# A change to a kernel

A Trainium2 kernel in raw Bass. Each change is traced through the code before it is run; then its result is given, and at the end why.

## The inputs

From the reference program:

~~~python
kernel_name = 'mk_adj_preln_d4_adj_r2_88bc3b'
~~~

The reference program's inputs, by name, type and shape:

~~~text
x: float32 [1354, 512]
adj: float32 [1354, 1354]
L1_gnn_adj_scaling_factor: float32 []
L1_gnn_weight: float32 [512, 512]
L1_gnn_wgt_alpha: float32 []
L1_gnn_act_alpha: float32 []
L1_gnn_act_alpha2: float32 []
L2_gnn_W1: float32 [512, 64]
L2_gnn_W2: float32 [64, 64]
L2_gnn_W3: float32 [512, 64]
L2_gnn_U1_0: float32 [512, 512]
L2_gnn_U1_1: float32 [512, 512]
L2_gnn_U2_0: float32 [512, 512]
L2_gnn_U2_1: float32 [512, 512]
L2_gnn_gamma: float32 [512]
L2_gnn_beta: float32 [512]
L3_gnn_W: float32 [8, 512, 64]
L3_gnn_a1: float32 [8, 64]
L3_gnn_a2: float32 [8, 64]
L3_gnn_W1: float32 [256, 512]
L3_gnn_b1: float32 [256]
L3_gnn_W2: float32 [128, 256]
L3_gnn_b2: float32 [128]
L3_gnn_W3: float32 [256, 128]
L3_gnn_b3: float32 [256]
L3_gnn_W4: float32 [512, 256]
L3_gnn_b4: float32 [512]
~~~

## The kernel

This version passes the check below. Parts that the changes do not touch are left out, as marked.

~~~python
import concourse.bass as bass
from concourse import mybir
F32 = mybir.dt.float32
BF16 = mybir.dt.bfloat16
ALU = mybir.AluOpType
ACT = mybir.ActivationFunctionType
AX_X = mybir.AxisListType.X
N, D, P = 1354, 512, 128
NT = -(-N // P)
NP = NT * P
DC = D // P
HEADS, HD, ATTN = 8, 64, 64
CHUNKS = [(0, 512), (512, 1024), (1024, N)]
# ... lines 14 to 21 stand in the diff
FAR = -1.0e30
ALPHA = 0.2
def build(nc, ins, out, spill, rows_dram):
    sem_names = """
# ... lines 26 to 46 stand in the diff
    def region(words):
        at[0] += words
        assert at[0] <= WORDS, at[0]
        return at[0] - words
    def view(off, words):
        return arena[:, off:off + words]
    def nodes(off):
        return view(off, NT * D).rearrange("p (t d) -> p t d", d=D)
    oF = [region(NT * D) for _ in range(4)]
    F = [nodes(o) for o in oF]
    oE = region(NT * NP)
    Smat = view(oE, NT * NP).rearrange("p (t n) -> p t n", n=NP)
    E = view(oE, NT * N).rearrange("p (t n) -> p t n", n=N)
    oU = region(4224) + 128
    scratch0 = view(oE + NT * N, N // 2).bitcast(BF16)
    U = view(oU, 2 * DC * D).rearrange("p (u c d) -> p u c d", u=2, c=DC)
    oST = region(2 * NP)
    ST = [view(oST + b * NP, NP) for b in range(2)]
    STk = [s.rearrange("p (k n) -> p k n", n=P) for s in ST]
    oPT = region(2 * NP)
    PT = [view(oPT + b * NP, NP) for b in range(2)]
    QKT = view(region(NP), NP)
    oXA = region(2 * D)
    XA = [view(oXA + b * D, D) for b in range(2)]
    oHT = region(2 * D)
    HT = [view(oHT + b * D, D) for b in range(2)]
    HTc = [h.rearrange("p (c n) -> p c n", n=P) for h in HT]
# ... lines 74 to 80 stand in the diff
    oQS = region(2 * P)
    QS = [view(oQS + b * P, P) for b in range(2)]
# ... lines 83 to 94 stand in the diff
    wq = view(oF[3], 1024).bitcast(BF16).rearrange("p (c d) -> p c d", d=D)
    XI = [view(oF[3] + 1024 + b * 256, 256).bitcast(BF16) for b in range(2)]
    XIT = [view(oF[3] + 1536 + b * 256, 256).bitcast(BF16) for b in range(2)]
    QT = [view(oF[3] + 2048 + b * 512, 512) for b in range(2)]
    SQ = [view(oF[3] + 3072 + b * 512, 512) for b in range(2)]
    w_raw = view(oU, 2048)
    w_cen = view(oU + 2048, 2048)
    w1t = view(oF[1], D)[0:ATTN, :]
    w2 = view(oF[1] + D, ATTN)[0:ATTN, :]
    stats = view(oQS, 6 * NT).rearrange("p (t s) -> p t s", s=6)
    lt = [view(oQS + 80 + i * NT, NT) for i in range(4)]
    A_PARTS = [[view(oF[3] + (2 * i + b) * NP // 2, NP // 2).bitcast(BF16) for b in range(2)] for i in range(3)]
# ... lines 107 to 129 left out
    sums = QKT[:, 0:N]
# ... lines 131 to 149 left out
    def tiles(body, after_two=None):
        def run(e):
            body(0, 0, 0)
            body(1, 1, 0)
            if after_two:
                after_two()
            with e.Fori(1, NT // 2) as p:
                body(2 * p, 0, p)
                body(2 * p + 1, 1, p)
            body(NT - 1, 0, NT // 2)
        return run
    def two_back(e, sem, t, base=0):
        if not isinstance(t, int) or t >= 2:
            e.wait_ge(sem, t + (base - 1))
    def ring_free(e, sem, h, k):
        if h * NT + k >= 4:
# ... lines 166 to 176 stand in the diff
        def _(e):
            def load_at_blocks(used, ends=None):
                def body(t, b, p):
                    two_back(e, S[used], t)
                    e.dma_start(ST[b], ins["adjT_blocks"][bass.ds(t, 1), :, :].rearrange("o p n -> (o p) n")).then_inc(S[f"at{b}_in"], 16)
                tiles(body, None if ends is None else lambda: end_stage(e, ends))(e)
            e.dma_start(w1t, ins["W1T"]).then_inc(S["attn_w_in"], 16)
            e.dma_start(w2, ins["L2_gnn_W2"]).then_inc(S["attn_w_in"], 16)
            e.dma_start(WQK[:, :, ATTN:], ins["L2_gnn_W3"].rearrange("(c p) m -> p c m", p=P)).then_inc(S["attn_w_in"], 16)
            e.dma_start(F[0], ins["x"].rearrange("(t p) d -> p t d", p=P)).then_inc(S["x_in"], 16)
# ... lines 187 to 197 left out
            load_at_blocks("p1_product")
            end_stage(e, 2)
            load_at_blocks("a_rest", 3)
            end_stage(e, 4)
            e.dma_start(spill.rearrange("(t p) d -> p t d", p=P), F[0]).then_inc(S["x_spilled"], 16)
            e.dma_start(U[:, 0], ins["L2_gnn_U1_0"].rearrange("(c p) d -> p c d", p=P)).then_inc(S["u_in"], 16)
            e.dma_start(U[:, 1], ins["L2_gnn_U1_1"].rearrange("(c p) d -> p c d", p=P)).then_inc(S["u_in"], 16)
            e.wait_ge(S["x_spilled"], 16)
# ... lines 206 to 219 stand in the diff
                e.dma_start(ST[b], ins["adj_rows"][bass.ds(t * P, P), :]).then_inc(S[f"row{b}_in"], 16)
                e.dma_start(PT[b], ins["adjT_rows"][bass.ds(t * P, P), :]).then_inc(S[f"row{b}_in"], 16)
            tiles(mask_rows, lambda: end_stage(e, 8))(e)
            end_stage(e, 9)
            e.dma_start(rows_dram[0:8, :], QKT[0:8, :]).then_inc(S["rows_out"], 16)
            e.wait_ge(S["rows_out"], 16)
            for b in range(2):
                e.dma_start(DB[b], rows_dram[b:b + 1, 0:N].to_broadcast([P, N])).then_inc(S[f"db{b}_in"], 16)
            with e.Fori(1, HEADS // 2) as p:
                for b in range(2):
                    e.wait_ge(S["dmax_kept"], 2 * p + b - 1)
                    e.dma_start(DB[b], rows_dram[bass.ds(2 * p + b, 1), 0:N].to_broadcast([P, N])).then_inc(S[f"db{b}_in"], 16)
# ... lines 232 to 258 left out
        def _(e):
            e.memset(ident, 0.0).then_inc(S["const_id0"], 1)
            e.memset(identb, 0.0).then_inc(S["const_id0"], 1)
            e.memset(ones, 1.0).then_inc(S["const_id0"], 1)
            e.wait_ge(S["const_id0"], 3)
            e.affine_select(out=ident, in_=ident, compare_op=ALU.not_equal, fill=1.0, base=0,
                            pattern=[[-1, P]], channel_multiplier=1).then_inc(S["const_ready"], 1)
            e.affine_select(out=identb, in_=identb, compare_op=ALU.not_equal, fill=1.0, base=0,
                            pattern=[[-1, P]], channel_multiplier=1).then_inc(S["const_ready"], 1)
            for i in range(2, 5):
                end_stage(e, i)
            def keep_h3(t, b, p):
# ... lines 271 to 298 stand in the diff
            for h in range(HEADS):
                for i, k in enumerate(BY_POOL):
                    e.wait_ge(S["t_ready"], h * len(BY_POOL) + (i + 1))
                    e.tensor_tensor(out=TP[k % 4], in0=TP[k % 4], in1=maskT[:, k, 0:N], op=ALU.add).then_inc(S["t_masked"], 1)
        @block.scalar
        def _(e):
            roots = [0]
            def root_of(width_, first=0):
                roots[0] += 1
                e.wait_ge(S["sqrt_in"], roots[0])
                e.activation(root[:, first:first + width_], rad[:, first:first + width_], ACT.Sqrt).then_inc(S["sqrt_out"], 1)
            e.wait_ge(S["w12_done"], 1)
            e.activation(WQK[:, :, 0:ATTN], ps[:, 7 * 512:7 * 512 + DC * ATTN].rearrange("p (c m) -> p c m", m=ATTN), ACT.Copy).then_inc(S["w12_kept"], 1)
            def norm_relu(ready, i):
                e.wait_ge(S["ln_affine"], i + 1)
                def body(t, b, p):
                    e.activation(F[1][:, t, :], F[0][:, t, :], ACT.Relu, scale=col(lna, t), bias=col(lnb, t)).then_inc(S[ready], 1)
# ... lines 316 to 329 left out
            tiles(norm_relu("h1_ready", 1))(e)
# ... lines 331 to 350 left out
            def keep_projections(t, b, p):
# ... lines 352 to 358 left out
                e.wait_ge(S["qk_done"], t + 1)
                e.activation(QKT[:, bass.ds(t * P, P)], bank(6 + b, P), ACT.Copy).then_inc(S["qk_kept"], 1)
            h3(0, 0)
            tiles(keep_projections)(e)
            end_stage(e, 5)
            def stage_q(s, t, b):
                two_back(e, S["logits"], t, NT * s)
                e.activation(QS[b][ATTN:, :], QKT[0:ATTN, bass.ds(t * P, P)], ACT.Copy).then_inc(S["q_staged"], 1)
            def softmax(s):
                def body(t, b, p):
                    if not isinstance(t, int) or t < NT - 1:
                        stage_q(s, t + 1, 1 - b)
# ... lines 371 to 446 stand in the diff
                two_back(e, S["x3_ready"], t)
                e.activation(XA[b], F[0][:, t, :], ACT.Identity, scale=col(lna, t), bias=col(lnb, t)).then_inc(S["y_ready"], 1)
            tiles(y_norm)(e)
            end_stage(e, 8)
            root_of(NT)
            e.wait_ge(S["ln_affine"], 5)
            def h4(t, b):
                two_back(e, S["h4_turned"], t)
                e.activation(XA[b], F[0][:, t, :], ACT.Relu, scale=col(lna, t), bias=col(lnb, t)).then_inc(S["h4_ready"], 1)
            def keep_wh(t, b, p):
                e.wait_ge(S["h4_turned"], t + 1)
# ... lines 458 to 489 left out
            def keep_head(h):
# ... lines 491 to 494 left out
                mine, other = slice(b * HD, (b + 1) * HD), slice((1 - b) * HD, (2 - b) * HD)
# ... lines 496 to 516 left out
        def _(e):
            chain = [0]
            roots = [0]
            def link(ins_):
                chain[0] += 1
                ins_.then_inc(S["link"], 1)
                e.wait_ge(S["link"], chain[0])
            def ts(out_, in_, s1, s2, op0, op1=None):
                if op1 is None:
                    return e.tensor_scalar(out_, in_, s1, None, op0)
                return e.tensor_scalar(out_, in_, s1, s2, op0, op1)
# ... lines 528 to 536 left out
            def layer_norm_stats(src):
                def body(t, b, p):
                    e.bn_stats(out=stats[:, t, :], in_=src[:, t, :]).then_inc(S["ln_stats"], 1)
                return body
# ... lines 541 to 550 left out
                e.scalar_tensor_tensor(out=lnb, in0=lt[0], scalar=-0.5, in1=lna, op0=ALU.mult, op1=ALU.mult).then_inc(S["ln_affine"], 1)
            def weight_spread():
# ... lines 553 to 555 left out
                e.scalar_tensor_tensor(out=w_raw, in0=w_cen, scalar=1.0, in1=w_cen, op0=ALU.mult, op1=ALU.mult,
                                       accum_out=small[:, 2:3]).then_inc(S["wsq_ready"], 1)
# ... lines 558 to 576 left out
            def sum_rows(t):
                b = t % 2
                e.wait_ge(S[f"row{b}_in"], 32 * (t // 2 + 1))
                e.scalar_tensor_tensor(out=Smat[:, t, :], in0=ST[b], scalar=0.0, in1=PT[b], op0=ALU.add, op1=ALU.add,
                                       accum_out=col(deg, t)).then_inc(S["deg_done"], 1)
# ... lines 582 to 658 left out
            tiles(add_p2)(e)
            end_stage(e, 4)
            layer_norm_columns(2)
            def keep_g0(t, b, p):
                e.wait_ge(S["g0_done"], t + 1)
                e.tensor_copy(F[2][:, t, :], bank(4 * b)).then_inc(S["g0_kept"], 1)
            tiles(keep_g0)(e)
            end_stage(e, 5)
            def row_max(s):
                def body(t, b, p):
# ... lines 669 to 721 stand in the diff
                e.wait_ge(S["pick0"], n + 1)
                e.tensor_tensor(out=Rem[b], in0=col(tau, t), in1=col(Fm, t), op=ALU.subtract).then_inc(S["pick1"], 1)
                e.scalar_tensor_tensor(out=Et, in0=Et, scalar=col(lo, t), in1=Et, op0=in_bracket, op1=ALU.mult).then_inc(S["pick1"], 1)
                e.wait_ge(S["pick1"], 2 * n + 2)
                e.tensor_tensor_scan(sc[:, 1:N + 1], Et, Pt, 0.0, ALU.add, ALU.subtract).then_inc(S["pick2"], 1)
                e.wait_ge(S["pick2"], n + 1)
                e.scalar_tensor_tensor(out=Et, in0=sc[:, 0:N], scalar=Rem[b], in1=Et, op0=ALU.is_lt, op1=ALU.mult).then_inc(S["pick3"], 1)
                e.wait_ge(S["pick3"], n + 1)
                e.scalar_tensor_tensor(out=Pt, in0=Pt, scalar=1.0, in1=Et, op0=ALU.mult, op1=ALU.max,
# ... lines 731 to 753 stand in the diff
                e.wait_ge(S["y_ready"], t + 1)
                e.tensor_tensor(out=XA[b], in0=XA[b], in1=gamma_b, op=ALU.mult).then_inc(S["y_a"], 1)
                e.wait_ge(S["y_a"], t + 1)
                e.wait_ge(S["x_beta"], t + 1)
                e.tensor_tensor(out=F[0][:, t, :], in0=XA[b], in1=F[1][:, t, :], op=ALU.add).then_inc(S["x3_ready"], 1)
                e.wait_ge(S["x3_ready"], t + 1)
                layer_norm_stats(F[0])(t, b, p)
            tiles(finish_y)(e)
            end_stage(e, 8)
            layer_norm_columns(4)
            e.wait_ge(S["wcat_in"], 48)
            def scores(t, b, p):
                e.wait_ge(S["wh_kept"], t + 1)
                if not isinstance(t, int) or t >= 1:
                    e.wait_ge(S["scores_kept"], 2 * t)
                for i, ab in enumerate((a1b, a2b)):
                    e.tensor_tensor(out=prod[i], in0=Wh[:, t, :], in1=ab, op=ALU.mult).then_inc(S["wh_prod"], 1)
                for i, dst in enumerate((es[:, t, :], ed[:, t, :])):
                    e.wait_ge(S["wh_prod"], 2 * t + i + 1)
                    e.tensor_reduce(out=dst, in_=prod[i].rearrange("p (h d) -> p h d", d=HD), op=ALU.add, axis=AX_X).then_inc(S["scores_kept"], 1)
                e.wait_ge(S[f"row{b}_in"], 32 * (p + 1 + (6, 5)[b]))
                ts(mneg[:, t, :], ST[b], 0.0, FAR, ALU.is_le, ALU.mult)
                ts(maskT[:, t, :], PT[b], 0.0, FAR, ALU.is_le, ALU.mult).then_inc(S["mask_done"], 1)
# ... lines 777 to 788 left out
                e.tensor_copy(Dm[:, :, bass.ds(h, 1)].rearrange("p t o -> p (t o)"), Dst[b]).then_inc(S["dmax_kept"], 1)
# ... lines 790 to 816 left out
                e.tensor_tensor(out=heads2, in0=heads2, in1=sums, op=ALU.mult).then_inc(S["ev_b"], 1)
# ... lines 818 to 824 left out
                e.scalar_tensor_tensor(out=dst, in0=neg, scalar=-1.0, in1=heads2, op0=ALU.add, op1=ALU.max).then_inc(S["enc_ready"], 1)
# ... lines 826 to 830 left out
                e.tensor_copy(low, AB[b][1]).then_inc(S["low_ready"], 1)
# ... lines 832 to 840 left out
                        e.tensor_tensor(out=T, in0=T, in1=maskT[:, k - 1, 0:N], op=ALU.add).then_inc(S["t_masked_own"], 1)
# ... lines 842 to 852 left out
                e.tensor_tensor(out=XA[b], in0=bank(6 + b), in1=b4b, op=ALU.add).then_inc(S["out_a"], 1)
                e.wait_ge(S["out_a"], t + 1)
                e.tensor_tensor(out=F[0][:, t, :], in0=XA[b], in1=F[0][:, t, :], op=ALU.add).then_inc(S["out_ready"], 1)
            tiles(finish)(e)
        @block.tensor
        def _(e):
            def product(acc, lhs, rhs, last_open=False):
                for k in range(NT):
                    last = e.matmul(acc, lhs[:, k, :], rhs[:, k, :], start=(k == 0), stop=(k == NT - 1 and not last_open))
                return last
            def adjacency_product(name, rhs, base_bank, loads_before, free, with_self):
                def body(t, b, p):
                    e.wait_ge(S[f"at{b}_in"], 16 * (loads_before[b] + p + 1))
                    two_back(e, S[free], t)
                    last = product(bank(base_bank + b), STk[b], rhs, with_self)
                    if with_self:
                        last = e.matmul(bank(base_bank + b), ident, rhs[:, t, :], start=False, stop=True)
                    last.then_inc(S[f"{name}_product"], 1)
                return body
# ... lines 872 to 911 left out
            def quantised_product(t, b, p):
                e.wait_ge(S["a_low"], t + 1)
                two_back(e, S["p2_added"], t)
                for i in range(3):
                    part = A_PARTS[i][b].rearrange("p (k n) -> p k n", n=P)
# ... lines 917 to 922 left out
            def project(acc, turned, weights):
                for c in range(DC):
                    last = e.matmul(acc, turned[:, c, :], weights[:, c, :], start=(c == 0), stop=(c == DC - 1))
                return last
            def turn(acc, tile):
                for c in range(DC):
                    last = e.transpose(acc[:, c * P:(c + 1) * P], tile[:, c * P:(c + 1) * P], ident)
                return last
            def h3(t, b, p):
# ... lines 932 to 934 left out
                e.wait_ge(S["h3_copied"], t + 1)
                two_back(e, S["g0_kept"], t)
                project(bank(4 * b), HTc[b], U[:, 0]).then_inc(S["g0_done"], 1)
                two_back(e, S["g1_kept"], t)
                project(bank(1 + 4 * b), HTc[b], U[:, 1]).then_inc(S["g1_done"], 1)
                two_back(e, S["qk_kept"], t)
                project(bank(6 + b, P), WQK, HTc[b]).then_inc(S["qk_done"], 1)
            tiles(h3)(e)
            end_stage(e, 5)
            def logits(s):
                def body(t, b, p):
# ... lines 946 to 998 stand in the diff
                e.wait_ge(S["h4_ready"], t + 1)
                two_back(e, S["h4_copied"], t)
                turn(bank(2 + b), XA[b]).then_inc(S["h4_turned"], 1)
                e.wait_ge(S["h4_copied"], t + 1)
                two_back(e, S["wh_kept"], t)
                project(bank(b), HTc[b], Wcat).then_inc(S["wh_done"], 1)
            tiles(wh)(e)
            e.wait_ge(S["scores_kept"], 2 * NT)
            for t in range(NT):
                last = e.transpose(ps[0:8, 4 * 512 + t * P:4 * 512 + (t + 1) * P], ed[:, t, :], ident)
            last.then_inc(S["ed_turned"], 1)
# ... lines 1010 to 1059 left out
def kernel(**inputs):
# ... lines 1061 to 1094 left out
    rows = nc.dram_tensor("score_rows", [24, NP], F32, kind="Internal").ap()
# ... lines 1096 to 1098 left out
~~~

## The check

Each version is built for the chip and then run in the instruction-level simulator with its race detector on. The run must end, and the outputs must be finite and agree with the reference within bounds. A version can fail by a data race, a semaphore race, a deadlock, NaN or inf, wrong values, a read of memory that it has not written, or a refusal by the build. The simulator fills memory that was never written with NaN and refuses most reads of bytes that still belong to an earlier tile.

## Change 1, to the kernel above

~~~diff
--- before.py
+++ after.py
@@ -14,8 +14,9 @@
 MAGIC = 1.5 * 2.0 ** 23
 ACT_LEVELS = 15.0
 WGT_LEVELS = 7.0
-GROUPS = ([(0, 3, 5), (5, 7, 8), (8, 10, NT)], [(0, 3, 5), (5, 9, NT)])
+EARLY_ROWS, OWN_ROWS, LATE_ROWS = range(0, 3), range(3, 9), range(9, NT)
 ROUNDS = 24
+PICK_AFTER = 20
 P_TOP = 0.9
 EPS = 1e-5
 EARLY = 7
@@ -26,21 +27,20 @@
         const_id0 const_ready x_in scal_in w_in attn_w_in wsum_ready wtot_done wsq_ready wtot2_done
         w12_done w12_kept sqrt_in sqrt_out link row0_in row1_in deg_done rsum_done l0_product
         l0_scaled l0_half at0_in at1_in p1_product p1_added a_high a_rest a_mid a_low p2_product
-        p2_added p3_product p3_scaled p3_added p4_product p4_scaled p4_added q_a q_b xi_ready
-        xi_turned xi_copied sup_done sup_a sup_b sup_c q_ready q_staged logits nmax exp_done
-        pt_turned pt_copied att_done ln_stats ln_affine h3_ready h3_kept h3_turned h3_copied g0_done
-        g1_done qk_done g0_kept g1_kept xa_ready xa_turned xa_copied xu_done xu_kept g2_done
-        qk2_done qk2_kept search_e search_s mid_ready act_sum rk_ready z_added qk_kept u_in
-        x_spilled pick0 pick1 pick2 pick3 keep_ready gam_in beta_in x_beta y_ready y_a x3_ready
-        x_back h4_ready h4_turned h4_copied wh_done wh_kept wh_prod scores_kept ed_turned ed_row
-        wcat_in mask_done rows_out db0_in db1_in dmax_step dmax_kept ab_ready ab_turned ab_rows
-        ab_out ab0_in ab1_in wh_staged low_ready t_ready t_own p_exp t_masked t_masked_own p_used h0_ready
-        h1_ready head_kept inverses ev_b ev_c ev_exp enc_ready mlp_in o1_done o1_kept o2_done
-        o2_kept o3_done o3_kept y4_done out_a out_ready out_stored
+        p2_added p3_product p3_added p4_product p4_added q_a q_b xi_ready xi_turned xi_copied
+        sup_done sup_a sup_b sup_c q_ready q_staged logits nmax exp_done pt_turned pt_copied
+        att_done ln_stats ln_affine h3_ready h3_kept h3_turned h3_copied g0_done g1_done qk_done
+        g0_kept g1_kept xa_ready xa_turned xa_copied xu_done xu_kept g2_done qk2_done qk2_kept
+        search_e search_s own_mid ctl mid_ready bracket_ready act_sum rk_ready g2_kept z_added
+        qk_kept u_in x_spilled pick0 pick1 pick2 pick3 keep_ready gam_in beta_in x_beta y_ready y_a
+        x3_ready x_back h4_ready h4_turned h4_copied wh_done wh_kept wh_prod scores_kept ed_turned
+        ed_row wcat_in mask_done rows_out db0_in db1_in dmax_step dmax_kept ab_ready ab_turned
+        ab_rows ab_out ab0_in ab1_in wh_staged low_ready t_ready t_own p_exp t_masked t_masked_own
+        p_used h0_ready h1_ready head_kept inverses ev_b ev_c ev_exp enc_ready mlp_in o1_done
+        o1_kept o2_done o2_kept o3_done o3_kept y4_done out_a out_ready out_stored
     """.split()
     S = {n: nc.alloc_semaphore(n) for n in sem_names}
-    STAGES = 11
-    stage = [nc.alloc_semaphore(f"stage{i}_ended") for i in range(STAGES)]
+    stage = {i: nc.alloc_semaphore(f"stage{i}_ended") for i in (2, 3, 4, 5, 7, 8, 9, 10)}
     WORDS = 53208
     arena = nc.alloc_sbuf_tensor("arena", [P, WORDS], F32)
     at = [0]
@@ -74,7 +74,6 @@
     ones = view(region(P), P)
     oL = region(3 * NT * HEADS)
     scratch1 = view(oHT + D, N // 2).bitcast(BF16)
-    SCRATCH = [scratch0, scratch1]
     ident = view(region(P), P)
     identb = view(region(P // 2), P // 2).bitcast(BF16)
     WQK = view(region(DC * P), DC * P).rearrange("p (c m) -> p c m", m=P)
@@ -83,12 +82,11 @@
     scal = view(region(8), 8)
     cols = [view(region(NT), NT) for _ in range(18)]
     (deg, dinv, rsum, rinv, lna, lnb, rad, root, nmax, Zs, tau, lo, hi, Fm, mid, ge, kept, rk) = cols
-    widths = view(region(ROUNDS + 1), ROUNDS + 1)
     small = view(region(16), 16)
     Dst = [view(region(NT), NT) for _ in range(2)]
     Rem = [view(region(1), 1) for _ in range(2)]
     ps = nc.alloc_psum_tensor("ps", [P, 8 * 512], F32)
-    act_scratch = ps[:, 1536:1536 + N]
+    OWN_SCRATCH = [ps[:, 1536:1536 + N], scratch0]
     bound, signs, base = deg, rsum, rad
     def bank(i, w=512):
         return ps[:, i * 512:i * 512 + w]
@@ -166,11 +164,23 @@
             e.wait_ge(sem, h * NT + k + 1 - (3 if k < 3 else 4))
     def head_bank(h, c):
         return bank((3 * h + c) % HEAD_BANKS)
+    def width(r):
+        return 2.0 ** -min(r + 1, ROUNDS)
     def col(c, t):
         return c[:, bass.ds(t, 1)]
     def end_stage(e, i):
         e.drain().then_inc(stage[i], 1)
         e.wait_ge(stage[i], 5)
+    TURNED = ([10, 14, 18, 27, 31, 35, 39, 43, 47], [6, 10, 14, 25, 29, 33, 37, 41, 45])
+    SCALED = [13, 18, 22, 31, 35, 39, 43, 47]
+    XA_TURNED = [16, 20, 29, 33, 37, 41, 45]
+    SCORES = [17, 21, 30, 34, 38, 42, 46]
+    G2_KEPT = [3, 5, 7, 9, 11, 13, 15, 17, 19, 21, 23]
+    P3_ADDED = list(range(1, NT + 1))
+    P4_ADDED = [(13 * t + 21) // 8 for t in range(NT)]
+    LEAD = (EARLY_ROWS, LATE_ROWS) * 2
+    ACT_SUMS = [2 * ROUNDS * sum(len(rows) for rows in LEAD[:n]) for n in range(4)]
+    MID_STEPS = [sum(1 + ROUNDS * len(rows) for rows in LEAD[:n]) for n in range(4)]
     block = nc.Block()
     with block:
         @block.sync
@@ -206,14 +216,16 @@
             load_at_blocks("p3_product", 5)
             e.dma_start(U[:, 0], ins["L2_gnn_U2_0"].rearrange("(c p) d -> p c d", p=P)).then_inc(S["u_in"], 16)
             e.dma_start(U[:, 1], ins["L2_gnn_U2_1"].rearrange("(c p) d -> p c d", p=P)).then_inc(S["u_in"], 16)
-            end_stage(e, 6)
+            e.wait_ge(S["att_done"], NT)
+            load_at_blocks("p4_product")
+            e.wait_ge(S["xu_done"], NT)
+            e.wait_ge(S["g2_done"], NT)
             e.dma_start(gamma_b, ins["gamma_b"]).then_inc(S["gam_in"], 16)
             e.dma_start(beta_b, ins["beta_b"]).then_inc(S["beta_in"], 16)
             e.dma_start(F[1], spill.rearrange("(t p) d -> p t d", p=P)).then_inc(S["x_back"], 16)
             e.dma_start(Wcat, ins["Wcat"].rearrange("(c p) m -> p c m", p=P)).then_inc(S["wcat_in"], 16)
             e.dma_start(a1b, ins["a1_b"]).then_inc(S["wcat_in"], 16)
             e.dma_start(a2b, ins["a2_b"]).then_inc(S["wcat_in"], 16)
-            load_at_blocks("p4_product")
             end_stage(e, 7)
             def mask_rows(t, b, p):
                 two_back(e, S["mask_done"], t)
@@ -271,28 +283,48 @@
                 e.wait_ge(S["h3_ready"], t + 1)
                 e.tensor_copy(F[1][:, t, :], XA[b]).then_inc(S["h3_kept"], 1)
             tiles(keep_h3)(e)
+            e.wait_ge(S["ln_affine"], 3)
             for b in range(2):
                 e.memset(PT[b][:, N:NP], 0.0)
+                e.memset(QS[b][0:ATTN, :], 0.0)
             end_stage(e, 5)
-            def add_g0(t, b, p):
-                e.wait_ge(S["p3_scaled"], t + 1)
-                e.tensor_tensor(out=F[2][:, t, :], in0=XA[b], in1=F[2][:, t, :], op=ALU.add).then_inc(S["p3_added"], 1)
-            tiles(add_g0)(e)
-            end_stage(e, 6)
+            ops = [0]
+            def step(ins_):
+                ops[0] += 1
+                ins_.then_inc(S["ctl"], 1)
+                e.wait_ge(S["ctl"], ops[0])
+            def steer(s, rows, g):
+                n = 2 * s + g
+                done = ACT_SUMS[n]
+                first = MID_STEPS[n]
+                mine = slice(rows[0], rows[-1] + 1)
+                step(e.tensor_scalar(tau[:, mine], Zs[:, mine], P_TOP, None, ALU.mult))
+                step(e.memset(base[:, mine], -0.5 - width(1)))
+                e.memset(mid[:, mine], -0.5).then_inc(S["mid_ready"], 1)
+                e.wait_ge(S["mid_ready"], first + 1)
+                for r in range(ROUNDS):
+                    for i, t in enumerate(rows):
+                        j = len(rows) * r + i
+                        c = slice(t, t + 1)
+                        e.wait_ge(S["act_sum"], done + 2 * j + 1)
+                        step(e.tensor_scalar(ge[:, c], signs[:, c], float(N), mid[:, c], ALU.add, ALU.mult))
+                        step(e.tensor_scalar(Fm[:, c], ge[:, c], 0.5, tau[:, c], ALU.mult, ALU.add))
+                        e.wait_ge(S["act_sum"], done + 2 * j + 2)
+                        step(e.tensor_scalar(ge[:, c], Fm[:, c], bound[:, c], width(r), ALU.is_ge, ALU.mult))
+                        e.tensor_tensor(out=mid[:, c], in0=ge[:, c], in1=base[:, c], op=ALU.add).then_inc(S["mid_ready"], 1)
+                        e.wait_ge(S["mid_ready"], first + 1 + j + 1)
+                        if r < ROUNDS - 1:
+                            step(e.tensor_scalar(base[:, c], mid[:, c], width(r + 2), None, ALU.subtract))
+                step(e.tensor_scalar(hi[:, mine], mid[:, mine], -1.0, None, ALU.mult))
+                e.tensor_scalar(lo[:, mine], hi[:, mine], 2.0 ** -ROUNDS, None, ALU.subtract).then_inc(S["bracket_ready"], 1)
+            for s in range(2):
+                e.wait_ge(S["exp_done"], NT * (s + 1))
+                steer(s, EARLY_ROWS, 0)
+                steer(s, LATE_ROWS, 1)
             e.wait_ge(S["beta_in"], 16)
             e.wait_ge(S["x_back"], 16)
-            def add_beta(t, b, p):
+            for t in range(NT):
                 e.tensor_tensor(out=F[1][:, t, :], in0=F[1][:, t, :], in1=beta_b, op=ALU.add).then_inc(S["x_beta"], 1)
-            tiles(add_beta)(e)
-            def add_z(t, b, p):
-                e.wait_ge(S["p4_scaled"], t + 1)
-                e.tensor_tensor(out=F[0][:, t, :], in0=XA[b], in1=F[0][:, t, :], op=ALU.add).then_inc(S["p4_added"], 1)
-            tiles(add_z)(e)
-            def add_attention(t, b, p):
-                e.wait_ge(S["xa_ready"], NT + t + 1)
-                e.tensor_tensor(out=F[0][:, t, :], in0=XA[b], in1=F[0][:, t, :], op=ALU.add).then_inc(S["z_added"], 1)
-            e.wait_ge(S["p4_added"], NT)
-            tiles(add_attention)(e)
             for i in (7, 8, 9, 10):
                 end_stage(e, i)
             e.memset(encT[:, :, N:NP], 0.0)
@@ -371,76 +403,79 @@
                     e.wait_ge(S["nmax"], NT * s + t + 1)
                     e.activation(E[:, t, :], ps[:, b * 1536:b * 1536 + N], ACT.Exp, bias=col(nmax, t), accum_out=col(Zs, t)).then_inc(S["exp_done"], 1)
                 return body
-            def halve(s, g, r):
-                n, (_, m, z) = s * len(GROUPS[0]) + g, GROUPS[s][g]
-                done = 2 * ROUNDS * sum(zz - mm for _, mm, zz in (GROUPS[0] + GROUPS[1])[:n])
-                e.wait_ge(S["mid_ready"], (ROUNDS + 1) * n + 1 + r)
-                for i, (func, sums) in enumerate(((ACT.Sign, signs), (ACT.Relu, bound))):
-                    for t in range(m, z):
-                        k = i * (z - m) + t - m
-                        if k:
-                            e.wait_ge(S["act_sum"], 2 * (z - m) * r + (done + k))
-                        e.activation(act_scratch, E[:, t, :], func, bias=mid[:, t:t + 1],
-                                     accum_out=sums[:, t:t + 1]).then_inc(S["act_sum"], 1)
-            def scale_product(s):
-                name = ("p3", "p4")[s]
-                def body(t, b, p):
-                    halve(s, 0, 2 * t)
-                    e.wait_ge(S[f"{name}_product"], t + 1)
-                    two_back(e, S[f"{name}_added"], t)
-                    e.activation(XA[b], bank(6 + b), ACT.Identity, scale=col(rinv, t)).then_inc(S[f"{name}_scaled"], 1)
-                    halve(s, 0, 2 * t + 1)
-                return body
+            def probe(s, rows, g, r, i):
+                n, t = 2 * s + g, rows[i]
+                j = len(rows) * r + i
+                done = ACT_SUMS[n] + 2 * j
+                e.wait_ge(S["mid_ready"], MID_STEPS[n] + 1 + max(0, j + 1 - len(rows)))
+                for k, (func, sums) in enumerate(((ACT.Sign, signs), (ACT.Relu, bound))):
+                    if done + k:
+                        e.wait_ge(S["act_sum"], done + k)
+                    e.activation(scratch1, E[:, t, :], func, bias=mid[:, t:t + 1],
+                                 accum_out=sums[:, t:t + 1]).then_inc(S["act_sum"], 1)
             def turned(s, t):
                 e.wait_ge(S["pt_turned"], NT * s + t + 1)
-                two_back(e, S["att_done"], t, NT * s)
+                if s or t >= 2:
+                    e.wait_ge(S["att_done"], NT * s + t - 1)
                 e.activation(ST[t % 2], ps[:, 0:NP], ACT.Copy).then_inc(S["pt_copied"], 1)
-            def attention_steps(s, t):
-                b = t % 2
-                def scaled():
-                    e.wait_ge(S["att_done"], NT * s + t + 1)
-                    e.wait_ge(S["rk_ready"], NT * s + t + 1)
-                    if s == 1:
-                        two_back(e, S["z_added"], t)
-                    e.activation(XA[b * s], bank(6), ACT.Identity, scale=col(rk, t)).then_inc(S["xa_ready"], 1)
-                def xa_turned():
-                    e.wait_ge(S["xa_turned"], t + 1)
-                    e.activation(HT[0], bank(7), ACT.Copy).then_inc(S["xa_copied"], 1)
-                def sums():
-                    e.wait_ge(S["xu_done"], t + 1)
-                    e.activation(F[0][:, t, :], bank(6), ACT.Copy).then_inc(S["xu_kept"], 1)
-                    e.wait_ge(S["g2_done"], t + 1)
-                    e.activation(F[3][:, t, :], bank(7), ACT.Copy)
-                def scores():
-                    e.wait_ge(S["qk2_done"], t + 1)
-                    e.activation(QKT[:, bass.ds(t * P, P)], bank(6, P), ACT.Copy).then_inc(S["qk2_kept"], 1)
-                def next_turned():
-                    if t + 1 not in [a for a, _, _ in GROUPS[s]] + [NT]:
-                        turned(s, t + 1)
-                if s:
-                    return [(.5, scaled), (.6, next_turned)]
-                return [(.4, scaled), (.45, xa_turned), (.5, next_turned), (.9, sums), (.95, scores)]
-            for s in range(2):
-                stage_q(s, 0, 0)
-                tiles(softmax(s))(e)
-                tiles(scale_product(s))(e)
-                halve(s, 0, ROUNDS - 2)
-                halve(s, 0, ROUNDS - 1)
-                e.wait_ge(S[("p3_added", "p4_added")[s]], NT)
-                for g, (a, m, z) in enumerate(GROUPS[s]):
-                    first = z - 3 if g + 1 < len(GROUPS[s]) else z
-                    turned(s, a)
-                    for t in range(a, first):
-                        for _, step in attention_steps(s, t):
-                            step()
-                    steps = [(int(ROUNDS * (t - first + part) / (z - first)), step)
-                             for t in range(first, z) for part, step in attention_steps(s, t)]
-                    for r in range(ROUNDS if steps else 0):
-                        halve(s, g + 1, r)
-                        for at_round, step in steps:
-                            if at_round == r:
-                                step()
-                end_stage(e, 6 + s)
+            def scaled(t):
+                e.wait_ge(S["att_done"], t + 1)
+                e.wait_ge(S["rk_ready"], t + 1)
+                if t >= 2:
+                    e.wait_ge(S["xa_turned"], t - 1)
+                e.activation(XA[t % 2], bank(6 + t % 2), ACT.Identity, scale=rk[:, t:t + 1]).then_inc(S["xa_ready"], 1)
+            def xa_turned(t):
+                e.wait_ge(S["xa_turned"], t + 1)
+                e.activation(F[3][:, t, :], bank(6 + t % 2), ACT.Copy).then_inc(S["xa_copied"], 1)
+            def scores(t):
+                e.wait_ge(S["qk2_done"], t + 1)
+                e.activation(QKT[:, t * P:(t + 1) * P], bank(6 + t % 2, P), ACT.Copy).then_inc(S["qk2_kept"], 1)
+            def keep_xu(t):
+                e.wait_ge(S["xu_done"], t + 1)
+                e.activation(F[0][:, t, :], bank(t % 2), ACT.Copy).then_inc(S["xu_kept"], 1)
+            def keep_g2(t):
+                e.wait_ge(S["g2_done"], t + 1)
+                e.activation(F[3][:, t, :], bank(2), ACT.Copy).then_inc(S["g2_kept"], 1)
+            stage_q(0, 0, 0)
+            tiles(softmax(0))(e)
+            for r in range(ROUNDS):
+                for i in range(len(EARLY_ROWS)):
+                    probe(0, EARLY_ROWS, 0, r, i)
+            for slot in range(ROUNDS * len(LATE_ROWS)):
+                probe(0, LATE_ROWS, 1, slot // len(LATE_ROWS), slot % len(LATE_ROWS))
+                if slot in TURNED[0]:
+                    turned(0, TURNED[0].index(slot))
+                if slot in SCALED:
+                    scaled(SCALED.index(slot))
+                if slot in XA_TURNED:
+                    xa_turned(XA_TURNED.index(slot))
+                if slot in SCORES:
+                    scores(SCORES.index(slot))
+            for t in range(len(SCALED), NT + 1):
+                if t < NT and t >= len(TURNED[0]):
+                    turned(0, t)
+                if t >= 1 and t - 1 >= len(SCALED):
+                    scaled(t - 1)
+                if t >= 1 and t - 1 >= len(XA_TURNED):
+                    xa_turned(t - 1)
+                if t >= 1 and t - 1 >= len(SCORES):
+                    scores(t - 1)
+            e.wait_ge(S["qk2_kept"], NT)
+            stage_q(1, 0, 0)
+            tiles(softmax(1))(e)
+            for r in range(ROUNDS):
+                for i in range(len(EARLY_ROWS)):
+                    probe(1, EARLY_ROWS, 0, r, i)
+                if r in G2_KEPT:
+                    keep_xu(G2_KEPT.index(r))
+                    keep_g2(G2_KEPT.index(r))
+            for slot in range(ROUNDS * len(LATE_ROWS)):
+                probe(1, LATE_ROWS, 1, slot // len(LATE_ROWS), slot % len(LATE_ROWS))
+                if slot in TURNED[1]:
+                    turned(1, TURNED[1].index(slot))
+            for t in range(len(TURNED[1]), NT):
+                turned(1, t)
+            end_stage(e, 7)
             root_of(NT)
             e.wait_ge(S["ln_affine"], 4)
             def y_norm(t, b, p):
@@ -669,53 +704,43 @@
                     e.wait_ge(S["logits"], NT * s + t + 1)
                     e.tensor_reduce(out=col(nmax, t), in_=ps[:, b * 1536:b * 1536 + N], op=ALU.max, axis=AX_X, negate=True).then_inc(S["nmax"], 1)
                 return body
-            def search(s, g):
-                a, m, z = GROUPS[s][g]
-                n, own, cs, sh = s * len(GROUPS[0]) + g, m - a, slice(a, z), slice(m, z)
-                before = (GROUPS[0] + GROUPS[1])[:n]
-                q, q0 = S["search_s"], 4 * ROUNDS * n
-                own0 = ROUNDS * sum(mm - aa for aa, mm, _ in before)
-                act0 = 2 * ROUNDS * sum(zz - mm for _, mm, zz in before)
-                def halve(r):
-                    def sum_above(j):
-                        t = a + j
-                        if j >= 2:
-                            e.wait_ge(S["search_e"], own * r + (own0 + j - 1))
-                        e.scalar_tensor_tensor(out=SCRATCH[j % 2], in0=E[:, t, :], scalar=mid[:, t:t + 1], in1=E[:, t, :],
-                                               op0=ALU.is_gt, op1=ALU.mult, accum_out=Fm[:, t:t + 1]).then_inc(S["search_e"], 1)
-                    sum_above(0)
-                    ts(base[:, cs], mid[:, cs], col(widths, r + 1), None, ALU.subtract).then_inc(q, 1)
-                    for j in range(1, own - 1):
-                        sum_above(j)
-                    e.wait_ge(S["act_sum"], 2 * (z - m) * r + (act0 + z - m))
-                    e.scalar_tensor_tensor(out=ge[:, sh], in0=signs[:, sh], scalar=float(N), in1=mid[:, sh],
-                                           op0=ALU.add, op1=ALU.mult).then_inc(q, 1)
-                    e.wait_ge(q, 4 * r + (q0 + 2))
-                    e.scalar_tensor_tensor(out=Fm[:, sh], in0=ge[:, sh], scalar=0.5, in1=tau[:, sh],
-                                           op0=ALU.mult, op1=ALU.add).then_inc(q, 1)
-                    sum_above(own - 1)
-                    e.wait_ge(q, 4 * r + (q0 + 3))
-                    e.wait_ge(S["act_sum"], 2 * (z - m) * r + (act0 + 2 * (z - m)))
-                    e.wait_ge(S["search_e"], own * r + (own0 + own))
-                    e.tensor_tensor(out=ge[:, cs], in0=Fm[:, cs], in1=bound[:, cs], op=ALU.is_ge).then_inc(q, 1)
-                    e.wait_ge(q, 4 * r + (q0 + 4))
-                    e.scalar_tensor_tensor(out=mid[:, cs], in0=ge[:, cs], scalar=col(widths, r), in1=base[:, cs],
-                                           op0=ALU.mult, op1=ALU.add).then_inc(S["mid_ready"], 1)
-                    e.wait_ge(S["mid_ready"], r + ((ROUNDS + 1) * n + 2))
-                link(e.tensor_copy(bound[:, a:m], tau[:, a:m]))
-                link(e.memset(mid[:, a:m], 0.5))
-                e.memset(mid[:, sh], -0.5).then_inc(S["mid_ready"], 1)
-                e.wait_ge(S["mid_ready"], (ROUNDS + 1) * n + 1)
-                with e.Fori(0, ROUNDS // 4) as i:
-                    for u in range(4):
-                        halve(4 * i + u)
-                link(e.tensor_copy(lo[:, a:m], mid[:, a:m]))
-                link(ts(hi[:, a:m], mid[:, a:m], 2.0 ** -ROUNDS, None, ALU.add))
-                link(ts(hi[:, sh], mid[:, sh], -1.0, None, ALU.mult))
-                link(ts(lo[:, sh], hi[:, sh], 2.0 ** -ROUNDS, None, ALU.subtract))
+            cs = slice(OWN_ROWS[0], OWN_ROWS[-1] + 1)
+            def halve(s, r):
+                own, n = len(OWN_ROWS), ROUNDS * s + r
+                q = 2 * n + 2 * s
+                for j, t in enumerate(OWN_ROWS):
+                    if own * n + j >= 2:
+                        e.wait_ge(S["search_e"], own * n + j - 1)
+                    e.scalar_tensor_tensor(out=OWN_SCRATCH[j % 2], in0=E[:, t, :], scalar=mid[:, t:t + 1], in1=E[:, t, :],
+                                           op0=ALU.is_gt, op1=ALU.mult, accum_out=Fm[:, t:t + 1]).then_inc(S["search_e"], 1)
+                    if j == 0:
+                        ts(base[:, cs], mid[:, cs], width(r + 1), None, ALU.subtract).then_inc(S["search_s"], 1)
+                e.wait_ge(S["search_e"], own * (n + 1))
+                e.tensor_tensor(out=ge[:, cs], in0=Fm[:, cs], in1=tau[:, cs], op=ALU.is_ge).then_inc(S["search_s"], 1)
+                e.wait_ge(S["search_s"], 2 * n + 2)
+                e.scalar_tensor_tensor(out=mid[:, cs], in0=ge[:, cs], scalar=width(r), in1=base[:, cs],
+                                       op0=ALU.mult, op1=ALU.add).then_inc(S["own_mid"], 1)
+                e.wait_ge(S["own_mid"], n + 1)
+            def add_p3(t):
+                e.wait_ge(S["p3_product"], t + 1)
+                e.scalar_tensor_tensor(out=F[2][:, t, :], in0=bank(6 + t % 2), scalar=rinv[:, t:t + 1], in1=F[2][:, t, :],
+                                       op0=ALU.mult, op1=ALU.add).then_inc(S["p3_added"], 1)
+            def add_p4(t):
+                e.wait_ge(S["p4_product"], t + 1)
+                e.wait_ge(S["xu_kept"], t + 1)
+                e.scalar_tensor_tensor(out=F[0][:, t, :], in0=bank(6 + t % 2), scalar=rinv[:, t:t + 1], in1=F[0][:, t, :],
+                                       op0=ALU.mult, op1=ALU.add).then_inc(S["p4_added"], 1)
+            def add_attention(t):
+                e.wait_ge(S["att_done"], NT + t + 1)
+                e.wait_ge(S["rk_ready"], NT + t + 1)
+                e.scalar_tensor_tensor(out=F[0][:, t, :], in0=bank(6 + t % 2), scalar=rk[:, t:t + 1], in1=F[0][:, t, :],
+                                       op0=ALU.mult, op1=ALU.add).then_inc(S["z_added"], 1)
+                e.wait_ge(S["z_added"], t + 1)
+                layer_norm_stats(F[0])(t, t % 2, 0)
             def select(s, t, b, in_bracket):
-                two_back(e, S["pt_turned"], t, NT * s)
                 n = NT * s + t
+                if n >= 2:
+                    e.wait_ge(S["pt_turned"], n - 1)
                 Et, Pt, sc = E[:, t, :], PT[b][:, 0:N], ps[:, 1536:1536 + N + 1]
                 e.scalar_tensor_tensor(out=Pt, in0=Et, scalar=col(hi, t), in1=Et, op0=ALU.is_gt, op1=ALU.mult,
                                        accum_out=col(Fm, t)).then_inc(S["pick0"], 1)
@@ -731,23 +756,35 @@
                                        accum_out=col(kept, t)).then_inc(S["keep_ready"], 1)
                 e.wait_ge(S["keep_ready"], n + 1)
                 e.reciprocal(col(rk, t), col(kept, t)).then_inc(S["rk_ready"], 1)
-            for r in range(ROUNDS + 1):
-                link(e.memset(widths[:, r:r + 1], 2.0 ** -min(r + 1, ROUNDS)))
+            def select_rows(s, rows):
+                link(e.memset(ps[:, 1536:1537], 0.0))
+                for t in rows:
+                    select(s, t, t % 2, ALU.is_gt if t in OWN_ROWS else ALU.is_ge)
+                    if s and t >= 2:
+                        add_attention(t - 2)
             for s in range(2):
                 tiles(row_max(s))(e)
                 e.wait_ge(S["exp_done"], NT * (s + 1))
-                link(ts(tau, Zs, P_TOP, None, ALU.mult))
-                for g, (a, m, z) in enumerate(GROUPS[s]):
-                    search(s, g)
-                    link(e.memset(ps[:, 1536:1537], 0.0))
-                    for t in range(a, z):
-                        select(s, t, t % 2, ALU.is_gt if t < m else ALU.is_ge)
-                if s == 1:
-                    def y_stats(t, b, p):
-                        e.wait_ge(S["z_added"], t + 1)
-                        layer_norm_stats(F[0])(t, b, p)
-                    tiles(y_stats)(e)
-                end_stage(e, 6 + s)
+                link(ts(tau[:, cs], Zs[:, cs], P_TOP, None, ALU.mult))
+                link(e.memset(mid[:, cs], 0.5))
+                for r in range(ROUNDS):
+                    halve(s, r)
+                    if s == 0 and r in P3_ADDED:
+                        add_p3(P3_ADDED.index(r))
+                    if s == 1 and r in P4_ADDED:
+                        add_p4(P4_ADDED.index(r))
+                    if r == PICK_AFTER:
+                        e.wait_ge(S["bracket_ready"], 2 * s + 1)
+                        select_rows(s, EARLY_ROWS)
+                link(e.tensor_copy(lo[:, cs], mid[:, cs]))
+                link(ts(hi[:, cs], mid[:, cs], 2.0 ** -ROUNDS, None, ALU.add))
+                select_rows(s, OWN_ROWS)
+                e.wait_ge(S["bracket_ready"], 2 * s + 2)
+                select_rows(s, LATE_ROWS)
+                if s:
+                    add_attention(NT - 2)
+                    add_attention(NT - 1)
+            end_stage(e, 7)
             layer_norm_columns(3)
             e.wait_ge(S["gam_in"], 16)
             def finish_y(t, b, p):
@@ -946,53 +983,71 @@
                     e.wait_ge(S["q_staged"], NT * s + t + 1)
                     two_back(e, S["exp_done"], t, NT * s)
                     for a, z in CHUNKS:
-                        last = e.matmul(ps[:, b * 1536 + a:b * 1536 + z], QS[b][ATTN:, :], QKT[ATTN:, a:z], start=True, stop=True)
+                        last = e.matmul(ps[:, b * 1536 + a:b * 1536 + z], QS[b], QKT[:, a:z], start=True, stop=True)
                     last.then_inc(S["logits"], 1)
                 return body
             def turn_pt(n, b):
                 e.wait_ge(S["keep_ready"], n + 1)
-                if not isinstance(n, int) or n >= 1:
+                if n:
                     e.wait_ge(S["pt_copied"], n)
                 for k in range(NT):
                     last = e.transpose(ps[:, k * P:(k + 1) * P], PT[b][:, k * P:(k + 1) * P], ident)
                 last.then_inc(S["pt_turned"], 1)
-            def attention(s, t, b, turn_next):
-                n = NT * s + t
+            def turn_xa(t):
+                e.wait_ge(S["xa_ready"], t + 1)
+                turn(bank(6 + t % 2), XA[t % 2]).then_inc(S["xa_turned"], 1)
+            def project_qk(t):
+                e.wait_ge(S["xa_copied"], t + 1)
+                project(bank(6 + t % 2, P), WQK, XT(t)).then_inc(S["qk2_done"], 1)
+            def XT(t):
+                return F[3][:, t, :].rearrange("p (c n) -> p c n", n=P)
+            def attention(s, t):
+                n, b = NT * s + t, t % 2
                 e.wait_ge(S["pt_copied"], n + 1)
-                if not isinstance(t, int) or t >= 1:
-                    e.wait_ge(S["xa_ready" if s else "qk2_kept"], n)
-                product(bank(6), STk[b], (F[1], F[3])[s]).then_inc(S["att_done"], 1)
-                if turn_next:
-                    turn_pt(n + 1, 1 - b)
-                if s == 0:
-                    e.wait_ge(S["xa_ready"], t + 1)
-                    turn(bank(7), XA[0]).then_inc(S["xa_turned"], 1)
-                    e.wait_ge(S["xa_copied"], t + 1)
-                    e.matmul(bank(6), ident, F[1][:, t, :], start=True, stop=False)
-                    for c in range(DC):
-                        last = e.matmul(bank(6), HTc[0][:, c, :], U[:, 0][:, c, :], start=False, stop=(c == DC - 1))
-                    last.then_inc(S["xu_done"], 1)
-                    project(bank(7), HTc[0], U[:, 1]).then_inc(S["g2_done"], 1)
-                    e.wait_ge(S["xu_kept"], t + 1)
-                    project(bank(6, P), WQK, HTc[0]).then_inc(S["qk2_done"], 1)
-            def group_attention(s, a, z):
-                turn_pt(NT * s + a, a % 2)
-                attention(s, a, a % 2, True)
-                pairs = (z - a - 2) // 2
-                if pairs:
-                    with e.Fori(0, pairs) as i:
-                        attention(s, 2 * i + (a + 1), (a + 1) % 2, True)
-                        attention(s, 2 * i + (a + 2), a % 2, True)
-                for t in range(a + 1 + 2 * pairs, z):
-                    attention(s, t, t % 2, t < z - 1)
-            for s in range(2):
-                tiles(logits(s))(e)
-                tiles(adjacency_product(("p3", "p4")[s], (F[3], F[2])[s], 6, ((12, 10), (18, 15))[s], ("p3_scaled", "p4_scaled")[s], True))(e)
-                if s == 0:
-                    e.wait_ge(S["u_in"], 64)
-                for a, _, z in GROUPS[s]:
-                    group_attention(s, a, z)
-                end_stage(e, 6 + s)
+                if t >= 2:
+                    e.wait_ge(S["z_added" if s else "qk2_kept"], t - 1)
+                for k in range(NT):
+                    if s == 0 and t and k == 4:
+                        turn_xa(t - 1)
+                    if s == 0 and t and k == 9:
+                        project_qk(t - 1)
+                    last = e.matmul(bank(6 + b), STk[b][:, k, :], (F[1], F[3])[s][:, k, :], start=(k == 0), stop=(k == NT - 1))
+                last.then_inc(S["att_done"], 1)
+            tiles(logits(0))(e)
+            tiles(adjacency_product("p3", F[3], 6, (12, 10), "p3_added", True))(e)
+            e.wait_ge(S["p3_added"], NT)
+            turn_pt(0, 0)
+            for t in range(NT):
+                attention(0, t)
+                if t < NT - 1:
+                    turn_pt(t + 1, (t + 1) % 2)
+            turn_xa(NT - 1)
+            project_qk(NT - 1)
+            e.wait_ge(S["qk2_kept"], NT)
+            e.wait_ge(S["pt_copied"], NT)
+            tiles(logits(1))(e)
+            e.wait_ge(S["u_in"], 64)
+            e.wait_ge(S["exp_done"], 2 * NT)
+            for t in range(NT):
+                b = t % 2
+                adjacency_product("p4", F[2], 6, (18, 15), "p4_added", True)(t, b, t // 2)
+                if t >= 2:
+                    e.wait_ge(S["xu_kept"], t - 1)
+                e.matmul(bank(b), ident, F[1][:, t, :], start=True, stop=False)
+                for c in range(DC):
+                    last = e.matmul(bank(b), XT(t)[:, c, :], U[:, 0][:, c, :], start=False, stop=(c == DC - 1))
+                last.then_inc(S["xu_done"], 1)
+                if t:
+                    e.wait_ge(S["g2_kept"], t)
+                project(bank(2), XT(t), U[:, 1]).then_inc(S["g2_done"], 1)
+            e.wait_ge(S["p4_added"], NT)
+            e.wait_ge(S["g2_kept"], NT)
+            turn_pt(NT, 0)
+            for t in range(NT):
+                attention(1, t)
+                if t < NT - 1:
+                    turn_pt(NT + t + 1, (t + 1) % 2)
+            end_stage(e, 7)
             end_stage(e, 8)
             e.wait_ge(S["wcat_in"], 48)
             def wh(t, b, p):
~~~

### Trace

1. Hunks, in order.
   - GROUPS becomes EARLY 0-2, OWN 3-8, LATE 9-10; `PICK_AFTER` is added.
   - `p3_scaled` and `p4_scaled` go, and `own_mid`, `ctl`, `bracket_ready` and `g2_kept` are added; `stage` has keys 2,3,4,5,7,8,9,10.
   - `SCRATCH` and `widths` go; `OWN_SCRATCH` is PSUM banks 3-5 and scratch0.
   - `width()` and the schedule lists appear.
   - sync: p4 blocks load after `att_done`, gamma/beta/x/Wcat after `xu_done` and `g2_done`.
   - gpsimd: zeroes QS[0:64], and `steer` writes tau, mid, base, ge, Fm, hi, lo.
   - scalar: `probe` into scratch1; turned XA goes to F[3].
   - vector: `halve` on own rows, `add_p3`, `add_p4`, `add_attention`.
   - tensor: K=128 logits, interleaved attention, p4 with xu in banks 0/1 and g2 in bank 2.

2. Stages. Does any engine still call stage 6? sync, gpsimd, scalar, vector and tensor each drop it and each call stage 7 once (gpsimd through `for i in (7, 8, 9, 10)`). The count of 5 is reached.

3. Logits with K=128. Rows 0-63 of QS must be zero. `stats` (66 words) and `lt` (80..124) overlay QS[0]. The memset follows `wait_ge(S["ln_affine"], 3)`, incremented by the `lnb` op that reads `lt[0]`, and stage 5 orders it before the logits. The next stats write is in `add_attention`, after vector's `exp_done` 22, which follows every logits matmul. QKT rows 0-63 hold finite projections, so the extra term is zero.

4. Scratch. scratch1 is 677 words from HT[1]: 512 in HT[1], 128 in `ones`, 37 in oL. Those bytes were already scratch, in the same phase. HT is no longer used there, since turned XA goes to F[3]. Successive probes wait for `act_sum` at `done + k`, so the writes are ordered. scratch0 leaves E by 677-594=83 words, inside the 128-word gap before U.

5. Own search. Six rows; global write g=6n+j waits for `search_e` g-1, so write g-2 to the same scratch has ended. `search_s` gains 2 per round and 2n+2 covers both base and ge. `own_mid` n+1 closes the mid write. At s=1, n starts at 24 and both counters continue. Round 0: base .25, mid .25 or .75.

6. `steer` against `probe`. EARLY: mid_ready 1 starts it; j=0,1,2 need 1; j=3 needs 2, the update of row 0. The last, j=71, needs 70, meaning 69 updates, the last of them j=68, the same row. LATE starts at MID_STEPS 73. ACT_SUMS are 0,144,240,384. gpsimd waits `done+2j+1` for signs and `done+2j+2` before it changes mid, so no probe still reads it. Base starts at -0.75 and the next base subtracts width(r+2), which matches what round r+1 needs. Dependent Pool operations go through `step`, a completion wait, or, behind a write of mid, through a wait on `mid_ready`. Operands are SBUF, so GpSimd never touches PSUM.

7. Does vector read tau or hi before gpsimd wrote them? EARLY selects wait `bracket_ready` 2s+1, LATE 2s+2. The increment is on the lo write, after hi and tau were stepped. At s=1 gpsimd rewrites tau after `exp_done` 22; logits(1) came after the last `keep_ready`, so old readers are finished. Columns of own rows are disjoint from the gpsimd ones.

8. PSUM banks 3-5. Early picks at r=20 use `sc` there between two halves. `halve` ends after `search_e` of all six, `select_rows` rewrites column 1536 with zero, and `keep_ready` closes each pick before halve(21). Logits(1) at t=1 writes banks 3-5 only after turn_pt(10) waited for keep_ready 11. No overlap.

9. Attention, s=0, banks 6/7. att(0) in bank 6, scaled(0), then turn_xa(0) into bank 6 while att(1) accumulates in bank 7. project_qk(0) goes to bank 6 at k=9, and att(2) waits `qk2_kept` 1. The two banks never share an open group with a clearing matmul. att(0) and att(1) start after `p3_added` 11.

10. Deadlock in that schedule? scalar: turned0 at slot 10, scaled0 13, turned1 14, xa_turned0 16, scores0 17, turned2 and scaled1 18, xa_turned1 20, scores1 21, scaled2 22, turned3 27. Tensor att(1) needs pt_copied 2 (14), xa_ready 1 (13), xa_copied 1 (16). turned2 needs turn_pt(2), which follows att(1). turned3 needs keep_ready 4, an own row, and no LATE bracket. At slot 47 turned8 needs keep_ready 9, own again. In the tail, t=8 does xa_turned(7) and scores(7); t=9 turned(9), which needs the LATE bracket, and all LATE probes are issued by then. t=11 does scaled(10), and tensor's trailing turn_xa(10) answers. It closes.

11. F[3] reuse. xa_turned writes it after p3's reads ended. xu(t), g2(t) and project_qk(t) read XT(t); keep_g2(t) overwrites it after `g2_done`. attention(1) waits `g2_kept` 11.

12. p4, s=1. Block counts 18/15 follow three rounds of 6/5. sync reloads ST after `att_done` 11. P4_ADDED is 2,4,5,7,9,10,12,14,15,17,18, all distinct and before round 20. add_p4(0) needs xu_kept 1, given in early round 3, which needs only p4(0) and xu(0). p4(2) waits p4_added 1. bank(b) waits xu_kept t-1, bank 2 waits g2_kept t. turn_pt(11) into banks 0-2 follows `p4_added` 11 and `g2_kept` 11.

13. s=1 picks. At round 20, add_attention(0) follows select(2); it needs att(1,0), hence turned(1,0) at slot 6, which depends on gpsimd, keep_ready 12, `p4_added` 11 and `g2_kept` 11. The last two additions follow LATE selects, with turned(9) and turned(10) after all probes. No cycle. Is PT[0] free at n=11 when only pt_turned 10 is asked? Vector's `exp_done` 22 implies logits(1), which tensor issued after turn_pt(10); the Trainium skill's TensorE page says matmuls complete in program order. Closed.

14. F[0] at add_attention: written by add_p4 on vector; tensor waited `p4_added` 11 before the attention whose `att_done` vector waits for. Stats follow `z_added`; ln_stats still gains 11.

15. The sync loads after `xu_done` and `g2_done`: F[1] was last read by xu, U by xu and g2. The placement of gamma, beta and Wcat is in lines left out; they were loaded in the second half before, beside the same live buffers. `x_beta` is incremented after `beta_in` and `x_back`.

16. Weighing. No fault stands. The riskiest access is the in-place F[3] chain with banks 6/7 shared by attention, turn and projection; `e.wait_ge(S["z_added" if s else "qk2_kept"], t - 1)` and the `g2_kept` waits close it. The residual risk is in the left-out lines. The forecast is a pass.

Verdict before the run: it passes the check (chance of passing: 84 in 100).

### Result

The version passed the check. It also gave the right result on a Trainium2 chip.

## Why change 1 passed

A near version deadlocked:

~~~text
DeadlockException: Deadlock detected!
simulate(): machine quiescent with 20 timeline(s) still parked — deadlock:
  core 0 I-1496: parked on SemWait { wait: SyncWait { sync_type: semaphore, id: 178, ant_name: Some("act_sum"), wait_mode: sem_ge_imm, wait_value: Some(179), wait_reg: None }, receive_overhead_ns: 35 }
  core 0 I-202: parked on SemWait { wait: SyncWait { sync_type: semaphore, id: 152, ant_name: Some("att_done"), wait_mode: sem_ge_imm, wait_value: Some(11), wait_reg: None }, receive_overhead_ns: 0 }
[cut]
~~~

From that version to this one:

~~~diff
--- before.py
+++ after.py
@@ -172,8 +172,8 @@
         e.drain().then_inc(stage[i], 1)
         e.wait_ge(stage[i], 5)
-    TURNED = ([6, 9, 12, 24, 26, 30, 33, 37, 41], [7, 10, 13, 25, 27, 31, 34, 38, 41])
-    SCALED = [9, 12, 15, 27, 30, 33, 37, 41, 45]
-    XA_TURNED = [10, 13, 16, 28, 31, 34, 38, 42, 46]
-    SCORES = [11, 14, 17, 29, 32, 35, 39, 43, 47]
+    TURNED = ([10, 14, 18, 27, 31, 35, 39, 43, 47], [6, 10, 14, 25, 29, 33, 37, 41, 45])
+    SCALED = [13, 18, 22, 31, 35, 39, 43, 47]
+    XA_TURNED = [16, 20, 29, 33, 37, 41, 45]
+    SCORES = [17, 21, 30, 34, 38, 42, 46]
     G2_KEPT = [3, 5, 7, 9, 11, 13, 15, 17, 19, 21, 23]
     P3_ADDED = list(range(1, NT + 1))
~~~

The place most easily broken is the slot order on scalar at s=0. `turn_xa(t)` is issued inside `attention(0, t + 1)`, which first waits `e.wait_ge(S["pt_copied"], n + 1)`. So `turned(0, t + 1)` must be issued on scalar before `xa_turned(t)`, which waits for `turn_xa(t)`. This rule comes from the code.

In the near version, `XA_TURNED` put `xa_turned(2)` at slot 16 but `TURNED` put `turned(0, 3)` at slot 24. Scalar blocks on `xa_turned` 3, tensor on `pt_copied` 4. The message fits: LATE starts at 144 and slots 0 to 16 give 34 sums, so `act_sum` stands at 178. The parked wait for 179 is likely gpsimd's for slot 17. The sync-side wait `att_done` 11 likely starves because only three attentions ended. The scalar and tensor waits are not in the visible part of the message.

Now `turned(0, 3)` is at 27 and `xa_turned(2)` at 29. All seven pairs hold: 14/16, 18/20, 27/29, 31/33, 35/37, 39/41, 43/45. In the tail, `turned(0, t)` precedes `xa_turned(t - 1)`.

The trace in hindsight. The forecast was right. Step 10 decided it: it names `pt_copied`, `xa_ready` and `xa_copied` as what att(1) needs, and walks the slots. But its walk stops at "turned3 27". It never sets 27 against `xa_turned(2)` at 29, a pair that the near version had reversed, so its closing is incomplete at the critical trip. The final step places the main risk in the F[3] chain and banks 6/7 rather than in this order.



Step 15 rests on left-out lines for where gamma, beta and Wcat lie. The simulator pass settles that doubt for the simulator. The chip run gave the right result.

To carry over. When an in-order engine's work is spread over hand-written slot lists, compare each list entry with the entry of the other list that its wait needs through the second engine, for every index, here `XA_TURNED[t]` against `TURNED[0][t + 1]`.
